# A change to a kernel

A Trainium2 kernel in raw Bass. Each change is traced through the code before it is run; then its result is given, and at the end why.

## The inputs

The reference program's inputs, by name, type and shape:

~~~text
x: float32 [2, 256, 256]
ctx_2048: float32 [2, 512, 256]
L0_attn_W_q: float32 [256, 256]
L0_attn_W_kv: float32 [256, 256]
L0_attn_W_o: float32 [256, 256]
L0_xattn_wq: float32 [256, 2048]
L0_xattn_wk: float32 [256, 512]
L0_xattn_wv: float32 [256, 512]
L0_xattn_wo: float32 [2048, 256]
L0_xattn_wk_ctx: float32 [256, 512]
L0_xattn_wv_ctx: float32 [256, 512]
L0_xattn_q_norm_w: float32 [128]
L0_xattn_k_norm_w: float32 [128]
L0_ffn_w_gate: float32 [1024, 256]
L0_ffn_w_up: float32 [1024, 256]
L0_ffn_w_down: float32 [256, 1024]
~~~

## The kernel

This version passes the check below. Parts that the changes do not touch are left out, as marked.

~~~python
from contextlib import ExitStack
import concourse.bass as bass
from concourse import mybir
F32 = mybir.dt.float32
F32R = mybir.dt.float32r
F16 = mybir.dt.float16
BF16 = mybir.dt.bfloat16
F8 = mybir.dt.float8e4
U32 = mybir.dt.uint32
I32 = mybir.dt.int32
ALU = mybir.AluOpType
ACT = mybir.ActivationFunctionType
AX = mybir.AxisListType
P = 128
B, L, D, T = 2, 256, 256, 512
SH, SD = 16, 16
NH, NKV, HD = 16, 4, 128
REP = NH // NKV
F = 1024
MXB = 32
TT = B * L // P
KD = D // P
# ... lines 23 to 30 stand in the diff
LIMIT = 60.0
CTX0, WKC, WVC, CTX1, WK, WV, WQ, WO, FFN = 0, 1, 2, 3, 4, 5, 6, 10, 14
CHUNKS = 20
RING = 3
ACT_SPLITS = 4
ITEMS = B * CT + TT
# ... lines 37 to 55 left out
def decoder_layer(nc, a, out):
    with ExitStack() as ctx:
        def sb(name, shape, dt):
            return ctx.enter_context(nc.sbuf_tensor(name, shape, dt))
        def sem(name):
            return ctx.enter_context(nc.semaphore(name))
# ... lines 62 to 68 stand in the diff
        small = sb("small", [P, 352], F32)
        shift = small[:, 0:1]
        bound = small[:, 1:4]
        minus_half = small[:, 4:36]
        norm_a = small[:, 36:164].rearrange("p (t c) -> p t c", t=TT)
        rms = small[:, 164:196].rearrange("p (i c) -> p i c", i=4)
# ... lines 75 to 88 stand in the diff
        w_down_t = sb("w_down_t", [P, F // P, D], BF16)
# ... lines 90 to 114 stand in the diff
        spec = scratch[:, 3072:5120].rearrange("p (t n) -> p t n", t=TT)
        w_ot = scratch[:, 5120:5632].rearrange("p (t n) -> p t n", t=KD)
        dft = scratch[:, 5632:5760]
        idft = scratch[:, 5760:6528].rearrange("p (t j n) -> p t j n", t=KD, j=3)
        m_out = scratch[:, 6528:7296].rearrange("p (j n) -> p j n", j=3)
        tri = scratch[:, 7296:7424]
        square = scratch[:, 7424:7936]
# ... lines 122 to 154 stand in the diff
        block = ctx.enter_context(nc.Block())
        def ring_arrived(eng, c):
            eng.wait_ge(ring_in[c % RING], 16 * (c // RING + 1))
        def chunk_source(c):
            if c in (CTX0, CTX1):
                b = 0 if c == CTX0 else 1
# ... lines 161 to 174 left out
        def _(sp):
            sp.dma_start(w_in[:, 0], a["w_q"].rearrange("(t p) i -> p t i", p=P)).then_inc(S["d_w_in"], 16)
            sp.dma_start(w_in[:, 1], a["w_kv"].rearrange("(t p) i -> p t i", p=P)).then_inc(S["d_w_in"], 16)
            for c in range(CHUNKS):
                if c >= RING:
                    prev = c - RING
                    if prev < FFN:
                        sp.wait_ge(S["split_low"], prev + 1)
                    else:
                        sp.wait_ge(S["w_quantised"], prev - FFN + 1)
                src = chunk_source(c)
                sp.dma_start(ring[:, c % RING].rearrange("p (k n) -> p k n", k=src.shape[1]), src)\
                    .then_inc(ring_in[c % RING], 16)
            for tt in range(TT):
                sp.wait_ge(S["y_done"], tt + 1)
                sp.dma_start(out.rearrange("(t p) n -> p t n", p=P)[:, tt, :], result[:, tt, :]).then_inc(S["d_out"], 16)
            sp.wait_ge(S["d_out"], 16 * TT)
        @block.gpsimd
# ... lines 193 to 198 stand in the diff
                i = ln[0]
                ln[0] += 1
                var = mean_var[:, i % 2, 1:2]
                pool.wait_ge(S["ln_stats"], i + 1)
                pool.tensor_scalar(var, var, LN_EPS, None, ALU.add).then_inc(S["ln_var"], 1)
                pool.wait_ge(S["ln_var"], i + 1)
                pool.tensor_tensor(var, var, minus_half[:, 0:1], ALU.pow).then_inc(S["ln_inv"], 1)
            def rms_inverse(i, slot, k):
                pool.wait_ge(S[k + "_sum"], i + 1)
                pool.tensor_scalar(rms[:, slot, 0:4], rms_in[:, slot, :], 1.0 / HD, RMS_EPS * WSCALE ** 2,
                                   ALU.mult, ALU.add).then_inc(S[k + "_var"], 1)
# ... lines 210 to 212 left out
            def scale_heads(i, slot, k, buf, roped):
                rms_inverse(i, slot, k)
                pool.wait_ge(S[k + "_roped"], i + 1)
                if roped:
                    pool.tensor_tensor(rot_a[:, buf], rot_a[:, buf], rot_b[:], ALU.add).then_inc(S[k + "_added"], 1)
# ... lines 218 to 222 left out
            for what, i in order:
                if what == "split" and i >= ACT_SPLITS:
                    ring_arrived(pool, i)
                    pool.tensor_scalar(pair[:, i, 0], ring[:, i % RING], WSCALE, 0.0, ALU.mult, ALU.add)\
                        .then_inc(S["split_high_p"], 1)
                elif what == "unit":
                    pool.wait_ge(S["norm_sum"], i + 1)
                    pool.tensor_tensor(norm_a[:, i], norm_a[:, i], minus_half, ALU.pow).then_inc(S["norm_inv"], 1)
                elif what == "norm":
                    ln_inverse()
                elif what == "kv_scale":
                    _, _, seq, _ = item_place(i)
                    scale_heads(i, i % 2, "k", i % 2, i - B * CT + 1 if seq else 0)
            def q_half(j):
                scale_heads(j, 2 + j % 2, "q", j % 2, j + 1)
            q_half(0)
            q_half(1)
# ... lines 240 to 267 stand in the diff
        def _(act):
            act.dma_start(table[:], a["table"]).then_inc(S["d_table"], 16)
            act.dma_start(rope_in, a["rope"]).then_inc(S["d_table"], 16)
            act.dma_start(dft, a["dft"]).then_inc(S["d_dft"], 16)
            act.dma_start(xt, a["x_t"].rearrange("(k p) n -> p k n", p=P)).then_inc(S["d_xt"], 16)
            act.dma_start(w_ot, a["w_ot"].rearrange("(t p) n -> p t n", p=P)).then_inc(S["d_w_ot"], 16)
# ... lines 274 to 276 left out
            def take_projection(i, k, bank, buf):
                act.wait_ge(S[k + "_projected"], i + 1)
                act.copy(rot_in[:, buf], bank)
                act.activation(rot_b[:], bank, ACT.Square).then_inc(S[k + "_out"], 1)
            for what, i in order:
                if what == "combine":
                    for s in range(4):
                        act.wait_ge(S["combined"], s + 1)
                        dst = (w_spec[:, 0], w_spec[:, 1], m_out[:, 0:2].rearrange("p j n -> p (j n)"), m_out[:, 2])[s]
                        act.copy(dst, ps[:, 6 + s % 2, 0:dst.shape[-1]]).then_inc(S["combine_out"], 1)
                elif what == "split" and i < ACT_SPLITS:
                    ring_arrived(act, i)
                    act.activation(pair[:, i, 0], ring[:, i % RING], ACT.Copy,
                                   scale=1.0 if i in (CTX0, CTX1) else WSCALE).then_inc(S["split_high"], 1)
                elif what == "project":
# ... lines 292 to 295 left out
                    act.activation(square, ps[:, 6 + i % 2], ACT.Square).then_inc(S["spec_out"], 1)
                elif what == "spectrum_turn":
# ... lines 298 to 300 left out
                    act.copy(prod_t[:, i % 2].rearrange("p j n -> p (j n)"), ps[:, 6 + i % 2, 0:384])\
                        .then_inc(S["spec_turn_out"], 1)
                elif what == "kv_project":
                    b, kt, _, _ = item_place(i)
                    if i >= 1:
                        act.wait_ge(S["k_scaled"], i)
# ... lines 307 to 316 stand in the diff
                    act.copy(kt_h[:, b, :, kt * P:(kt + 1) * P], ps[:, 4 + i % 2].rearrange("p (g n) -> p g n", g=NKV))\
                        .then_inc(S["k_high"], 1)
                elif what == "x1_turn":
                    act.wait_ge(S["x1_turned"], i + 1)
                    act.copy(x1_pair[:, 0, :, i * P:(i + 1) * P], ps[:, 6 + i % 2, 0:256].rearrange("p (k n) -> p k n", k=KD))\
                        .then_inc(S["x1_high"], 1)
            def q_take(j):
                if j >= 1:
                    act.wait_ge(S["q_scaled"], j)
                else:
# ... lines 327 to 369 stand in the diff
                else:
                    act.copy(w_down_t[:, :, (f - 4) * P:(f - 3) * P], src.rearrange("p (k n) -> p k n", k=F // P))\
# ... lines 372 to 391 stand in the diff
                act.copy(xq_t.rearrange("p k n -> p (k n)"), half16(ps[:, 6])[:, 0:256]).then_inc(S["xq_out"], 1)
                act.wait_ge(S["gate_up_done"], tt + 1)
                if tt >= 1:
                    act.wait_ge(S["gated"], tt)
                act.activation(silu, ps[:, 0:2].rearrange("p c n -> p (c n)"), ACT.Silu).then_inc(S["silu_done"], 1)
                act.wait_ge(S["iq_turned"], tt + 1)
                act.copy(iq_t.rearrange("p k n -> p (k n)"), half16(ps[:, 4])).then_inc(S["iq_out"], 1)
        @block.vector
        def _(dve):
            count = {}
            def step(ins, name):
                count[name] = count.get(name, 0) + 1
                ins.then_inc(S[name], 1)
                dve.wait_ge(S[name], count[name])
            dve.wait_ge(S["d_table"], 32)
            swapped = [w.rearrange("p (c d) -> p c d", c=2)[:, ::-1, :] for w in (wqn, wkn)]
            for m, w in enumerate((wqn, wkn)):
                straight = w.rearrange("p (c d) -> p c d", c=2)
                for half in range(2):
                    dst = [rope[:, 2 * m + s, half * P:(half + 1) * P].rearrange("p (c d) -> p c d", c=2) for s in (0, 1)]
                    dve.tensor_tensor(dst[0], cos_t[:, half], straight, ALU.mult)
# ... lines 413 to 427 stand in the diff
                else:
                    dve.wait_ge(S["split_high_p"], high)
                dve.scalar_tensor_tensor(out=dst, in0=ring[:, c % RING], scalar=scale, in1=h,
                                         op0=ALU.mult, op1=ALU.subtract).then_inc(S["split_low"], 1)
            ln = [0]
            def layer_norm(src, bank, dst, y, done):
# ... lines 434 to 441 left out
                dve.wait_ge(S["ln_inv"], i + 1)
# ... lines 443 to 446 left out
            def rotate(i, k, slot, buf, table_row, half):
# ... lines 448 to 450 left out
                src = heads(rot_in[:, buf])
# ... lines 452 to 464 left out
            for what, i in order:
# ... lines 466 to 513 left out
                elif what == "kv_turn":
                    b, kt, _, _ = item_place(i)
                    dve.wait_ge(S["k_high"], i + 1)
                    dve.tensor_tensor(kt_l[:, b, :, kt * P:(kt + 1) * P], ps[:, 4 + i % 2].rearrange("p (g n) -> p g n", g=NKV),
                                      kt_h[:, b, :, kt * P:(kt + 1) * P], ALU.subtract).then_inc(S["k_low"], 1)
            def q_rotate(j):
                if j >= 2:
                    dve.wait_ge(S["q_turned"], j - 1)
                else:
                    dve.wait_ge(S["k_turned"], ITEMS)
                rotate(j, "q", 2 + j % 2, j % 2, 0, j % 2)
            def q_low(j):
                n, half = j // 2, j % 2
                dve.wait_ge(S["q_high"], j + 1)
# ... lines 528 to 569 stand in the diff
                if n % NKV:
                    dve.wait_ge(S["attn_added"], n)
                res = x1[:, 2 * b:2 * b + 2].rearrange("p t n -> p (t n)")
                dve.scalar_tensor_tensor(out=res, in0=ps[:, 7], scalar=WSCALE ** -2, in1=res, op0=ALU.mult, op1=ALU.add)\
                    .then_inc(S["attn_added"], 1)
# ... lines 575 to 585 left out
            def quantise_weight(f, part):
                c = FFN + f
                y = ring[:, c % RING]
                name = "mx_step"
                if part == 0:
                    ring_arrived(dve, c)
                    block_exponents(y, 32, name, 2, 0.25)
                    step(dve.tensor_tensor(blocks(y), blocks(y), per_block(block_inv, 32), ALU.mult), name)
                elif part == 1:
                    if f >= 1:
                        dve.wait_ge(S["ffn_turned"], f)
                    step(dve.tensor_scalar(w_unit[:].bitcast(U32), y.bitcast(U32), EXPONENT, None, ALU.bitwise_and), name)
                    step(dve.tensor_scalar(w_unit[:], w_unit[:], 1.0, 1.5 * 2.0 ** 22, ALU.max, ALU.mult), name)
                elif part == 2:
                    step(dve.tensor_tensor(y, y, w_unit[:], ALU.add), name)
                    step(dve.tensor_tensor(y, y, w_unit[:], ALU.subtract), name)
                else:
                    step(dve.tensor_scalar(y, y, 6.0, -6.0, ALU.min, ALU.max), name)
                    dve.tensor_tensor(blocks(w_quant), blocks(y), per_block(block_scale, 32), ALU.mult)\
                        .then_inc(S["w_quantised"], 1)
            def quantise_activation(src, n, dst, done):
                nb, name = n // MXB, "x_quant_step"
                block_exponents(src, nb, name, -4, 16.0)
                step(dve.tensor_tensor(blocks(y8[:, 0:n]), blocks(src), per_block(block_inv, nb), ALU.mult, saturate=False), name)
                step(dve.tensor_scalar(clipped[:, 0:n], y8[:, 0:n], 7.5 / 64, -7.5 / 64, ALU.min, ALU.max), name)
                dve.tensor_tensor(blocks(dst), blocks(clipped[:, 0:n]), per_block(block_scale, nb), ALU.mult)\
                    .then_inc(S[done], 1)
# ... lines 613 to 653 stand in the diff
            for tt in range(TT):
                if tt % 2 == 0:
                    dve.wait_ge(S["attn_added"], (tt // 2 + 1) * NKV)
                layer_norm(x1[:, tt], None, x_tok[:, tt], None, "normed")
                dve.wait_ge(S["normed"], TT + tt + 1)
                if tt >= 1:
                    dve.wait_ge(S["iq_turned"], tt)
                quantise_activation(x_tok[:, tt], D, xq, "x_quantised")
                dve.wait_ge(S["silu_done"], tt + 1)
                if tt >= 1:
                    dve.wait_ge(S["i_quantised"], tt)
                step(dve.tensor_tensor(inter, silu, ps[:, 2:4].rearrange("p c n -> p (c n)"), ALU.mult), "gated")
                dve.wait_ge(S["xq_turned"], tt + 1)
                quantise_activation(inter, F, iq, "i_quantised")
                dve.wait_ge(S["down_done"], tt + 1)
                layer_norm(x_tok[:, tt], ps[:, 5, 0:256], result[:, tt], y_tail[:, tt % 2], "y_done")
        @block.tensor
        def _(pe):
            free = {6: None, 7: None}
            def take(bank):
                if free[bank] is not None:
                    pe.wait_ge(S[free[bank][0]], free[bank][1])
            def three(dst, lhs, rhs, start, stop):
                pe.matmul(dst, lhs[0], rhs[0], start=start, stop=False)
                pe.matmul(dst, lhs[0], rhs[1], start=False, stop=False)
                return pe.matmul(dst, lhs[1], rhs[0], start=False, stop=stop)
            def chunk(slot, k):
                return [pair[:, slot, s, k * W:(k + 1) * W] for s in (0, 1)]
            for what, i in order:
# ... lines 683 to 701 left out
                elif what == "project":
                    bank = 6 + i % 2
# ... lines 704 to 710 left out
                elif what == "cumsum":
                    bank = 6 + i
# ... lines 713 to 720 left out
                elif what == "spectrum_turn":
                    bank, half = 6 + i % 2, i % 2
# ... lines 723 to 728 left out
                elif what == "attn_out":
                    bank = 6 + i % 2
# ... lines 731 to 737 left out
                elif what == "x1_turn":
                    bank = 6 + i % 2
# ... lines 740 to 745 left out
                elif what == "kv_project":
# ... lines 747 to 749 left out
                    slots = (WK, WV) if seq else (WKC, WVC)
# ... lines 751 to 753 left out
                    for m, name in enumerate(("k_projected", "v_projected")):
                        if m == 1 and i >= 2:
                            pe.wait_ge(S["v_out"], i - 1)
                        for k in range(KD):
                            if seq:
                                t0 = (2 * b + half) * P
# ... lines 760 to 764 left out
                elif what == "kv_turn":
                    if i >= 2:
                        pe.wait_ge(S["k_low"], i - 1)
                    pe.wait_ge(S["k_scaled"], i + 1)
                    for g in range(NKV):
                        last = pe.transpose(ps[:, 4 + i % 2, g * P:(g + 1) * P], rot_a[:, i % 2, g * P:(g + 1) * P], ident)
                    last.then_inc(S["k_turned"], 1)
# ... lines 772 to 784 stand in the diff
                for h in range(REP):
                    last = pe.transpose(ps[:, 6, h * P:(h + 1) * P], rot_a[:, j % 2, h * P:(h + 1) * P], ident)
# ... lines 787 to 842 stand in the diff
                pe.wait_ge(S["o_low"], n + 1)
                pe.wait_ge(S["split_low"], WO + g + 1)
                for qb in range(2):
# ... lines 846 to 890 stand in the diff
                take(6)
                for k in range(KD):
                    last = pe.transpose(half16(ps[:, 6])[:, k * P:(k + 1) * P], iq[:, k * P:(k + 1) * P], ident_b[:])
                last.then_inc(S["xq_turned"], 1)
                free[6] = ("xq_out", tt + 1)
# ... lines 896 to 902 stand in the diff
                    for k in range(KD):
                        last = pe.matmul(ps[:, c], xq_t[:, k], w_gate_up_t[:, k, c * W:(c + 1) * W], start=(k == 0), stop=(k == KD - 1))
# ... lines 905 to 911 stand in the diff
                pe.wait_ge(S["iq_out"], tt + 1)
                if tt >= 1:
                    pe.wait_ge(S["y_done"], tt)
                for k in range(F // P):
                    last = pe.matmul(ps[:, 5, 0:256], iq_t[:, k], w_down_t[:, k], start=(k == 0), stop=(k == F // P - 1))
                last.then_inc(S["down_done"], 1)
def _tables(np):
    i = np.arange(P)
    ident = np.eye(P, dtype=np.float32)
    causal = np.where(i[:, None] > i[None, :], np.float32(-1e30), np.float32(0)).astype(np.float32)
# ... lines 922 to 940 left out
def kernel(**inputs):
# ... lines 942 to 945 left out
    ident, rope, dft, idft, tri = _tables(np)
# ... lines 947 to 962 left out
~~~

## The check

Each version is built for the chip and then run in the instruction-level simulator with its race detector on. The run must end, and the outputs must be finite and agree with the reference within bounds. A version can fail by a data race, a semaphore race, a deadlock, NaN or inf, wrong values, a read of memory that it has not written, or a refusal by the build. The simulator fills memory that was never written with NaN and refuses most reads of bytes that still belong to an earlier tile.

## Change 1, to the kernel above

~~~diff
--- before.py
+++ after.py
@@ -23,8 +23,11 @@
 CT = T // P
 KT = CT + L // P
 NG = B * NKV
-UNITS = NG * KT
 W = 512
+UNITS = [(kt, qb) for kt in range(KT) for qb in range(2) if kt < KT - 1 or qb == 1]
+NU = len(UNITS)
+PBUF, SBANKS, LAG = 4, 3, 2
+VW = HD + 1
 WSCALE = 256.0
 RMS_EPS, LN_EPS = 1e-6, 1e-5
 EXPONENT = 0x7F800000
@@ -62,7 +65,6 @@
         table = sb("table", [P, 3 * P], F32)
         ident, wqn, wkn = (table[:, m * P:(m + 1) * P] for m in range(3))
         ones = sb("ones", [P, P], F32)
-        ones_r = sb("ones_r", [P, P], F32R)
         ident_b = sb("ident_b", [P, P], BF16)
         causal_b = sb("causal_b", [P, P], BF16)
         rope = sb("rope", [P, 4, 256], F32)
@@ -75,14 +77,12 @@
         stats = small[:, 196:208].rearrange("p (i c) -> p i c", i=2)
         mean_var = small[:, 208:212].rearrange("p (i c) -> p i c", i=2)
         rowsum = small[:, 212:220]
-        rowsum_l = small[:, 220:228]
         block_max = small[:, 228:260]
         block_inv = small[:, 260:292]
         block_scale = small[:, 292:324]
         rms_in = small[:, 324:340].rearrange("p (i c) -> p i c", i=4)
-        rowsum_r = sb("rowsum_r", [P, 2, 8], F32R)
         ring = sb("ring", [P, RING, 1024], F32)
-        pair = sb("pair", [P, 10, 2, 1024], F16)
+        pair = sb("pair", [P, FFN, 2, 1024], F16)
         x_tok = sb("x_tok", [P, TT, D], F32)
         x1 = sb("x1", [P, TT, D], F32)
         x1_pair = sb("x1_pair", [P, 2, KD, B * L], F16)
@@ -90,25 +90,20 @@
         w_gate_up_t = pair[:, 4:6].rearrange("p s c n -> p (s c n)").bitcast(BF16).rearrange("p (k n) -> p k n", k=KD)
         kt_h = sb("kt_h", [P, B, NKV, KT * P], F16)
         kt_l = sb("kt_l", [P, B, NKV, KT * P], F16)
-        v_raw = sb("v_raw", [P, B * KT, NKV * HD], F32)
-        rope_in = v_raw[:, B * KT - 2:].rearrange("p t n -> p (t n)")[:, 0:640]
+        values_in = sb("values_in", [P, B * KT, NKV, VW], F32)
+        rot_in = sb("rot_in", [P, 2, W], F32)
+        rot_a = sb("rot_a", [P, 2, W], F32)
+        rot_b = sb("rot_b", [P, W], F32)
+        o_pair = sb("o_pair", [P, 2, 1024], F16)
+        scratch = sb("scratch", [P, 10752], F32)
+        tail = scratch[:, 5120:10752]
+        p_f = scratch[:, 0:PBUF * W].rearrange("p (i n) -> p i n", i=PBUF)
+        o_tok = scratch[:, 2048:3072].rearrange("p (q h d) -> p q h d", q=2, h=REP)
+        qt = scratch[:, 3072:5120].bitcast(F16).rearrange("p (i c n) -> p i c n", i=2, c=2)
+        rope_in = scratch[:, 8192:8832]
         causal = rope_in[:, 0:P]
         cos_t = rope_in[:, 128:384].rearrange("p (h c d) -> p h c d", h=2, c=2)
         sin_t = rope_in[:, 384:640].rearrange("p (h c d) -> p h c d", h=2, c=2)
-        v_h = sb("v_h", [P, 2, KT, HD], F32R)
-        v_l = sb("v_l", [P, 2, KT, HD], F32R)
-        rot_in = sb("rot_in", [P, 2, W], F32)
-        rot_a = sb("rot_a", [P, 2, W], F32)
-        rot_b = sb("rot_b", [P, W], F32)
-        p_h = sb("p_h", [P, 2, 1024], F32R)
-        p_l = sb("p_l", [P, 2, 1024], F32R)
-        o_pair = sb("o_pair", [P, 2, 1024], F16)
-        diag = sb("diag", [P, 2, 4, P], F32R)
-        scratch = sb("scratch", [P, 8192], F32)
-        p_f = scratch[:, 0:3072].rearrange("p (i n) -> p i n", i=3)
-        acc = scratch[:, 3072:5120].rearrange("p (i n) -> p i n", i=2)
-        o_raw = scratch[:, 5120:6144]
-        qt = scratch[:, 6144:8192].bitcast(F16).rearrange("p (i c n) -> p i c n", i=2, c=2)
         w_in = scratch[:, 0:1024].rearrange("p (m t i) -> p m t i", m=2, t=KD)
         xt = scratch[:, 1024:2048].rearrange("p (k n) -> p k n", k=KD)
         w_spec = scratch[:, 2048:3072].rearrange("p (k n) -> p k n", k=KD)
@@ -122,33 +117,37 @@
         prod = scratch[:, 0:1024].rearrange("p (h n) -> p h n", h=2)
         prod_t = scratch[:, 1024:1792].rearrange("p (i j n) -> p i j n", i=2, j=3)
         y_ln = scratch[:, 7424:7936].rearrange("p (i n) -> p i n", i=2)
-        silu = scratch[:, 0:1024]
-        inter = scratch[:, 1024:2048]
-        y8 = scratch[:, 2048:2304].bitcast(F8)
-        clipped = scratch[:, 2304:2816].bitcast(BF16)
-        iq = scratch[:, 2816:3328].bitcast(BF16)
-        xq_t = scratch[:, 3328:3456].bitcast(BF16).rearrange("p (k n) -> p k n", k=KD)
-        iq_t = scratch[:, 3456:3968].bitcast(BF16).rearrange("p (k n) -> p k n", k=F // P)
-        result = scratch[:, 3968:4992].rearrange("p (t n) -> p t n", t=TT)
-        y_tail = scratch[:, 4992:5504].rearrange("p (i n) -> p i n", i=2)
+        silu = tail[:, 0:1024]
+        inter = tail[:, 1024:2048]
+        y8 = tail[:, 2048:2304].bitcast(F8)
+        clipped = tail[:, 2304:2816].bitcast(BF16)
+        iq = tail[:, 2816:3328].bitcast(BF16)
+        xq_t = tail[:, 3328:3456].bitcast(BF16).rearrange("p (k n) -> p k n", k=KD)
+        iq_t = tail[:, 3456:3968].bitcast(BF16).rearrange("p (k n) -> p k n", k=F // P)
+        result = tail[:, 3968:4992].rearrange("p (t n) -> p t n", t=TT)
+        y_tail = tail[:, 4992:5504].rearrange("p (i n) -> p i n", i=2)
         w_unit = sb("w_unit", [P, 1024], F32)
         w_quant = w_unit[:, 0:512].bitcast(BF16)
         ps = ctx.enter_context(nc.psum_tensor("ps", [P, 8, W], F32))
         def scores_bank(u):
-            return ps[:, 2 * (u % 2):2 * (u % 2) + 2, :]
-        o_banks = ps[:, 4:6, :]
+            return ps[:, u % SBANKS]
+        def o_place(qb, h):
+            return (3 + qb, h) if h < 3 else (5, qb)
+        def o_slots(bank):
+            slots = 3 if bank < 5 else 2
+            return ps[:, bank, 0:slots * VW].rearrange("p (c e) -> p c e", c=slots)
         def half16(bank):
             return bank.bitcast(BF16)
         S = {n: sem(n) for n in (
             "d_table d_w_in d_xt d_dft d_w_ot d_idft_tri d_x d_out "
-            "combine_out spec_out spec_turn_out k_out v_out k_high x1_high split_high exp_done p_high "
-            "q_out q_high o_out o_high ffn_turn_out silu_done xq_out iq_out "
+            "combine_out spec_out spec_turn_out k_out v_out k_high x1_high split_high exp_done "
+            "q_out q_high o_high ffn_turn_out silu_done xq_out iq_out "
             "consts const_step split_low norm_sum unit_done product_step product_done residual ln_stats ln_step normed "
-            "k_sum k_roped k_low x1_low p_low q_sum q_roped q_low v_split recip recip_h recip_l diag_done "
-            "normalised o_low attn_added mx_step w_quantised x_quant_step x_quantised gated i_quantised y_done "
-            "pool_consts split_high_p norm_inv ln_var ln_inv k_var k_inv k_added k_scaled q_var q_inv q_added q_scaled summed "
+            "k_sum k_roped k_low x1_low q_sum q_roped q_low recip drained "
+            "o_low attn_added mx_step w_quantised x_quant_step x_quantised gated i_quantised y_done "
+            "pool_consts split_high_p norm_inv ln_var ln_inv k_var k_inv k_added k_scaled q_var q_inv q_added q_scaled "
             "combined projected cumsummed spec_turned attn_out_done k_projected v_projected k_turned x1_turned "
-            "scored pv_done q_projected q_turned row_summed spread wo_done ffn_turned xq_turned gate_up_done iq_turned down_done"
+            "scored pv_done q_projected q_turned o_turned wo_done ffn_turned xq_turned gate_up_done iq_turned down_done"
         ).split()}
         ring_in = [sem(f"ring_in{i}") for i in range(RING)]
         order = prologue_order()
@@ -193,6 +192,7 @@
         def _(pool):
             pool.memset(ones[:], 1.0).then_inc(S["pool_consts"], 1)
             pool.memset(minus_half, -0.5).then_inc(S["pool_consts"], 1)
+            pool.memset(values_in[:, :, :, HD:VW], 1.0).then_inc(S["pool_consts"], 1)
             pool.wait_ge(S["pool_consts"], 2)
             ln = [0]
             def ln_inverse():
@@ -240,28 +240,15 @@
             def wo_high(g):
                 c = WO + g
                 ring_arrived(pool, c)
-                pool.tensor_scalar(pair[:, c - WO, 0], ring[:, c % RING], WSCALE, 0.0, ALU.mult, ALU.add)\
+                pool.tensor_scalar(pair[:, c, 0], ring[:, c % RING], WSCALE, 0.0, ALU.mult, ALU.add)\
                     .then_inc(S["split_high_p"], 1)
-            def add_probs(n, kt):
-                u = n * KT + kt
-                a_n = acc[:, n % 2]
-                pool.wait_ge(S["exp_done"], u + 1)
-                if kt == 1:
-                    if n >= 2:
-                        pool.wait_ge(S["row_summed"], n - 1)
-                    pool.tensor_tensor(a_n, p_f[:, (u - 1) % 3], p_f[:, u % 3], ALU.add).then_inc(S["summed"], 1)
-                else:
-                    pool.wait_ge(S["summed"], n * (KT - 1) + kt - 1)
-                    lo = W if kt == KT - 1 else 0
-                    pool.tensor_tensor(a_n[:, lo:], a_n[:, lo:], p_f[:, u % 3, lo:], ALU.add).then_inc(S["summed"], 1)
             for n in range(NG):
-                for kt in range(KT):
-                    if kt >= 1:
-                        add_probs(n, kt)
-                    if n + 1 < NG and kt in (1, 2):
-                        q_half(2 * (n + 1) + kt - 1)
-                    if n == 0 and kt in (2, 3, 4, 5):
-                        wo_high(kt - 2)
+                if n + 1 < NG:
+                    q_half(2 * (n + 1))
+                    q_half(2 * (n + 1) + 1)
+                if n == 0:
+                    for g in range(NKV):
+                        wo_high(g)
             for tt in range(2 * TT):
                 ln_inverse()
         @block.scalar
@@ -307,10 +294,9 @@
                     if i >= 2:
                         act.wait_ge(S["k_roped"], i - 1)
                     take_projection(i, "k", ps[:, i % 2], i % 2)
-                    if i == 0:
-                        act.wait_ge(S["consts"], 1)
                     act.wait_ge(S["v_projected"], i + 1)
-                    act.copy(v_raw[:, b * KT + kt], ps[:, 2 + i % 2]).then_inc(S["v_out"], 1)
+                    act.copy(values_in[:, b * KT + kt, :, 0:HD], ps[:, 2 + i % 2].rearrange("p (g d) -> p g d", g=NKV))\
+                        .then_inc(S["v_out"], 1)
                 elif what == "kv_turn":
                     b, kt, _, _ = item_place(i)
                     act.wait_ge(S["k_turned"], i + 1)
@@ -327,43 +313,30 @@
                     act.wait_ge(S["k_scaled"], ITEMS)
                 if j >= 2:
                     act.wait_ge(S["q_roped"], j - 1)
-                take_projection(j, "q", ps[:, 6], j % 2)
+                take_projection(j, "q", ps[:, 6 + j % 2], j % 2)
             def q_high(j):
                 n, half = j // 2, j % 2
                 act.wait_ge(S["q_turned"], j + 1)
                 if n >= 2:
-                    act.wait_ge(S["scored"], (n - 1) * KT)
+                    act.wait_ge(S["scored"], (n - 1) * NU)
                 act.copy(qt[:, n % 2, 0, half * W:(half + 1) * W], ps[:, 6]).then_inc(S["q_high"], 1)
             for j in range(2):
                 q_take(j)
                 q_high(j)
             def probs(u):
-                kt = u % KT
-                lo = W if kt == KT - 1 else 0
                 act.wait_ge(S["scored"], u + 1)
-                if u >= 3:
-                    m = u - 3
-                    act.wait_ge(S["summed"], (m // KT) * (KT - 1) + max(m % KT, 1))
-                    act.wait_ge(S["p_low"], m + 1)
-                act.activation(p_f[:, u % 3, lo:], scores_bank(u).rearrange("p c n -> p (c n)")[:, lo:], ACT.Exp,
-                               bias=shift, scale=HD ** -0.5).then_inc(S["exp_done"], 1)
-                act.wait_ge(S["exp_done"], u + 1)
-                if u >= 2:
-                    act.wait_ge(S["pv_done"], u - 1)
-                act.copy(p_h[:, u % 2, lo:], p_f[:, u % 3, lo:]).then_inc(S["p_high"], 1)
-            def o_take(n):
-                act.wait_ge(S["pv_done"], (n + 1) * KT)
-                if n >= 1:
-                    act.wait_ge(S["o_low"], n)
-                act.copy(o_raw, o_banks.rearrange("p c n -> p (c n)")).then_inc(S["o_out"], 1)
+                if u >= PBUF:
+                    act.wait_ge(S["pv_done"], u - PBUF + 1)
+                act.activation(p_f[:, u % PBUF], scores_bank(u), ACT.Exp, bias=shift, scale=HD ** -0.5)\
+                    .then_inc(S["exp_done"], 1)
             def o_high(n):
-                act.wait_ge(S["normalised"], 2 * (n + 1))
+                act.wait_ge(S["o_turned"], n + 1)
                 if n >= 1:
                     act.wait_ge(S["wo_done"], n)
-                act.copy(o_pair[:, 0], o_raw).then_inc(S["o_high"], 1)
+                act.copy(o_pair[:, 0], ps[:, 6:8].rearrange("p c n -> p (c n)")).then_inc(S["o_high"], 1)
             def ffn_take(f):
                 act.wait_ge(S["ffn_turned"], f + 1)
-                src = half16(ps[:, 6])
+                src = half16(ps[:, 7])
                 if f < 4:
                     act.copy(w_gate_up_t[:, :, f * W:(f + 1) * W], src.rearrange("p (k n) -> p k n", k=KD))\
                         .then_inc(S["ffn_turn_out"], 1)
@@ -372,20 +345,16 @@
                         .then_inc(S["ffn_turn_out"], 1)
             act.wait_ge(S["consts"], 1)
             for n in range(NG):
-                for kt in range(KT):
-                    u = n * KT + kt
-                    probs(u)
-                    if n + 1 < NG and kt in (0, 1):
-                        q_take(2 * (n + 1) + kt)
-                    if n >= 1 and kt == 1:
-                        o_take(n - 1)
-                    if kt == 2 and 1 <= n <= 6:
+                for t in range(NU):
+                    probs(n * NU + t)
+                    if n + 1 < NG and t in (2, 3):
+                        q_take(2 * (n + 1) + t - 2)
+                    if n >= 1 and t == 5:
+                        o_high(n - 1)
+                    if n + 1 < NG and t in (7, 9):
+                        q_high(2 * (n + 1) + (t - 7) // 2)
+                    if 1 <= n <= 6 and t == 10:
                         ffn_take(n - 1)
-                    if n + 1 < NG and kt in (3, 4):
-                        q_high(2 * (n + 1) + kt - 3)
-                    if n >= 1 and kt == 5:
-                        o_high(n - 1)
-            o_take(NG - 1)
             o_high(NG - 1)
             for tt in range(TT):
                 act.wait_ge(S["xq_turned"], tt + 1)
@@ -413,15 +382,12 @@
                     dve.tensor_tensor(dst[1], sin_t[:, half], swapped[m], ALU.mult)
                 dve.tensor_reduce(bound[:, m:m + 1], w, AX.X, ALU.max, apply_absolute_value=True)
             dve.tensor_copy(ident_b[:], ident)
-            dve.tensor_copy(causal_b[:], causal)
-            dve.wait_ge(S["pool_consts"], 1)
-            step(dve.tensor_copy(ones_r[:], ones[:]), "const_step")
+            step(dve.tensor_copy(causal_b[:], causal), "const_step")
             step(dve.tensor_tensor(bound[:, 2:3], bound[:, 0:1], bound[:, 1:2], ALU.mult), "const_step")
             step(dve.tensor_scalar(bound[:, 2:3], bound[:, 2:3], -(HD ** 0.5), LIMIT, ALU.mult, ALU.add), "const_step")
             dve.tensor_scalar(shift, bound[:, 2:3], 0.0, None, ALU.min).then_inc(S["consts"], 1)
             def split_low(c, high, scale):
-                dst = pair[:, c if c < WO else c - WO, 1]
-                h = pair[:, c if c < WO else c - WO, 0]
+                dst, h = pair[:, c, 1], pair[:, c, 0]
                 ring_arrived(dve, c)
                 if c < ACT_SPLITS:
                     dve.wait_ge(S["split_high"], high)
@@ -528,42 +494,22 @@
                 cols = slice(half * W, (half + 1) * W)
                 dve.tensor_tensor(qt[:, n % 2, 1, cols], ps[:, 6], qt[:, n % 2, 0, cols], ALU.subtract)\
                     .then_inc(S["q_low"], 1)
-            def v_split(n):
-                b, g = divmod(n, NKV)
-                if n >= 2:
-                    dve.wait_ge(S["pv_done"], (n - 1) * KT)
-                else:
-                    dve.wait_ge(S["v_out"], ITEMS)
-                src = v_raw[:, b * KT:(b + 1) * KT, g * HD:(g + 1) * HD]
-                step(dve.tensor_copy(v_h[:, n % 2], src), "v_split")
-                dve.tensor_tensor(v_l[:, n % 2], src, v_h[:, n % 2].bitcast(F32), ALU.subtract).then_inc(S["v_split"], 1)
-                count["v_split"] += 1
-            def p_low(u):
-                lo = W if u % KT == KT - 1 else 0
-                dve.wait_ge(S["p_high"], u + 1)
-                dve.tensor_tensor(p_l[:, u % 2, lo:], p_f[:, u % 3, lo:], p_h[:, u % 2, lo:].bitcast(F32), ALU.subtract)\
-                    .then_inc(S["p_low"], 1)
-            def reciprocals(n):
-                dve.wait_ge(S["row_summed"], n + 1)
-                step(dve.reciprocal(rowsum, ps[:, 7, 0:8]), "recip")
-                step(dve.tensor_copy(rowsum_r[:, 0], rowsum), "recip_h")
-                step(dve.tensor_tensor(rowsum_r[:, 1], rowsum, rowsum_r[:, 0].bitcast(F32), ALU.subtract), "recip_l")
-            def make_diag(n, qb):
-                i = 2 * n + qb
-                if i >= 1:
-                    dve.wait_ge(S["spread"], i)
-                for part in range(2):
-                    r = rowsum_r[:, part, 4 * qb:4 * qb + 4].bitcast(F32).unsqueeze(2).broadcast_to([P, 4, P])
-                    last = dve.tensor_tensor(diag[:, part], ident.unsqueeze(1).broadcast_to([P, 4, P]), r, ALU.mult)
-                last.then_inc(S["diag_done"], 1)
-            def normalise(n, qb):
-                dve.wait_ge(S["spread"], 2 * n + qb + 1)
-                dve.wait_ge(S["o_out"], n + 1)
-                cols = slice(qb * W, (qb + 1) * W)
-                dve.tensor_tensor(o_raw[:, cols], ps[:, 7], o_raw[:, cols], ALU.mult).then_inc(S["normalised"], 1)
+            def drain(n):
+                dve.wait_ge(S["pv_done"], (n + 1) * NU)
+                if n >= 1:
+                    dve.wait_ge(S["o_turned"], n)
+                for bank in (3, 4, 5):
+                    o = o_slots(bank)
+                    slots = o.shape[1]
+                    inverse = rowsum[:, (bank - 3) * 3:(bank - 3) * 3 + slots]
+                    dst = o_tok[:, bank - 3, 0:3] if bank < 5 else o_tok[:, :, 3]
+                    step(dve.reciprocal(inverse, o[:, :, HD]), "recip")
+                    dve.tensor_tensor(dst, o[:, :, 0:HD], inverse.unsqueeze(2).broadcast_to([P, slots, HD]), ALU.mult)\
+                        .then_inc(S["drained"], 1)
             def o_low(n):
                 dve.wait_ge(S["o_high"], n + 1)
-                dve.tensor_tensor(o_pair[:, 1], o_raw, o_pair[:, 0], ALU.subtract).then_inc(S["o_low"], 1)
+                dve.tensor_tensor(o_pair[:, 1], ps[:, 6:8].rearrange("p c n -> p (c n)"), o_pair[:, 0], ALU.subtract)\
+                    .then_inc(S["o_low"], 1)
             def add_heads(n):
                 b = n // NKV
                 dve.wait_ge(S["wo_done"], n + 1)
@@ -613,41 +559,27 @@
             for j in range(2):
                 q_rotate(j)
                 q_low(j)
-            v_split(0)
             for n in range(NG):
-                for kt in range(KT):
-                    u = n * KT + kt
-                    p_low(u)
-                    if n + 1 < NG and kt in (0, 1):
-                        q_rotate(2 * (n + 1) + kt)
-                    if n >= 2 and kt == 1:
-                        add_heads(n - 2)
-                    if n >= 1 and kt == 3:
-                        reciprocals(n - 1)
-                        make_diag(n - 1, 0)
-                    if n >= 1 and kt == 4:
-                        normalise(n - 1, 0)
-                        make_diag(n - 1, 1)
-                    if n >= 1 and kt == 5:
-                        normalise(n - 1, 1)
+                for t in range(NU):
+                    if n >= 1 and t == 2:
+                        drain(n - 1)
+                    if n + 1 < NG and t in (3, 4):
+                        q_rotate(2 * (n + 1) + t - 3)
+                    if n >= 1 and t == 5:
                         o_low(n - 1)
-                    if n == 0 and kt >= 2:
-                        split_low(WO + kt - 2, ITEMS and WO + kt - 2 - ACT_SPLITS + 1, WSCALE)
-                    if n < 6 and kt in (1, 2, 3, 4):
-                        quantise_weight(n, kt - 1) if n else None
-                    if n + 1 < NG and kt in (3, 4):
-                        q_low(2 * (n + 1) + kt - 3)
-                    if n + 1 < NG and kt == 2:
-                        v_split(n + 1)
+                    if n < 6 and t in (0, 6, 8, 10):
+                        quantise_weight(n, (0, 6, 8, 10).index(t)) if n else None
+                    if n == 0 and t in (5, 6, 7, 8):
+                        split_low(WO + t - 5, WO + t - 5 - ACT_SPLITS + 1, WSCALE)
+                    if n >= 1 and t == 8:
+                        add_heads(n - 1)
+                    if n + 1 < NG and t in (7, 9):
+                        q_low(2 * (n + 1) + (t - 7) // 2)
                 if n == 0:
                     for part in range(4):
                         quantise_weight(0, part)
             n = NG - 1
-            add_heads(n - 1)
-            reciprocals(n)
-            for qb in range(2):
-                make_diag(n, qb)
-                normalise(n, qb)
+            drain(n)
             o_low(n)
             add_heads(n)
             xq = iq[:, 0:256]
@@ -772,13 +704,13 @@
             def q_project(j):
                 n, half = j // 2, j % 2
                 b, g = divmod(n, NKV)
-                take(6)
+                take(6 + j % 2)
                 pe.wait_ge(S["split_low"], WQ + g + 1)
                 t0 = (2 * b + half) * P
                 for k in range(KD):
-                    last = three(ps[:, 6], [x1_pair[:, s, k, t0:t0 + P] for s in (0, 1)], chunk(WQ + g, k), k == 0, k == KD - 1)
+                    last = three(ps[:, 6 + j % 2], [x1_pair[:, s, k, t0:t0 + P] for s in (0, 1)], chunk(WQ + g, k), k == 0, k == KD - 1)
                 last.then_inc(S["q_projected"], 1)
-                free[6] = ("q_out", j + 1)
+                free[6 + j % 2] = ("q_out", j + 1)
             def q_turn(j):
                 take(6)
                 pe.wait_ge(S["q_scaled"], j + 1)
@@ -787,56 +719,46 @@
                 last.then_inc(S["q_turned"], 1)
                 free[6] = ("q_low", j + 1)
             def scores(u):
-                n, kt = divmod(u, KT)
+                n, (kt, qb) = u // NU, UNITS[u % NU]
                 b, g = divmod(n, NKV)
-                if u >= 2:
-                    pe.wait_ge(S["exp_done"], u - 1)
-                else:
+                if u >= SBANKS:
+                    pe.wait_ge(S["exp_done"], u - SBANKS + 1)
+                elif u == 0:
                     pe.wait_ge(S["k_out"], ITEMS)
                     pe.wait_ge(S["v_out"], ITEMS)
-                if kt == 0:
+                if u % NU == 0:
                     pe.wait_ge(S["q_low"], 2 * n + 2)
                     pe.wait_ge(S["k_low"], ITEMS)
                 keys = [k[:, b, g, kt * P:(kt + 1) * P] for k in (kt_h, kt_l)]
-                for qb in range(2):
-                    if kt == KT - 1 and qb == 0:
-                        continue
-                    bank = scores_bank(u)[:, qb]
-                    masked = kt >= CT and kt - CT == qb
-                    last = three(bank, keys, [qt[:, n % 2, s, qb * W:(qb + 1) * W] for s in (0, 1)], True, not masked)
-                    if masked:
-                        last = pe.matmul(bank.rearrange("p (h n) -> p h n", h=REP), ident_b[:],
-                                         causal_b[:].unsqueeze(1).broadcast_to([P, REP, P]), start=False, stop=True)
+                masked = kt - CT == qb
+                last = three(scores_bank(u), keys, [qt[:, n % 2, s, qb * W:(qb + 1) * W] for s in (0, 1)], True, not masked)
+                if masked:
+                    last = pe.matmul(scores_bank(u).rearrange("p (h n) -> p h n", h=REP), ident_b[:],
+                                     causal_b[:].unsqueeze(1).broadcast_to([P, REP, P]), start=False, stop=True)
                 last.then_inc(S["scored"], 1)
             def values(u):
-                n, kt = divmod(u, KT)
-                pe.wait_ge(S["p_low"], u + 1)
-                if kt == 0:
-                    pe.wait_ge(S["v_split"], 2 * n + 2)
-                    if n >= 1:
-                        pe.wait_ge(S["o_out"], n)
-                vs = [v[:, n % 2, kt] for v in (v_h, v_l)]
+                n, (kt, qb) = u // NU, UNITS[u % NU]
+                b, g = divmod(n, NKV)
+                pe.wait_ge(S["exp_done"], u + 1)
+                if u == 0:
+                    pe.wait_ge(S["pool_consts"], 3)
+                if n >= 1 and kt == 0:
+                    pe.wait_ge(S["drained"], 3 * n)
+                for h in range(REP):
+                    bank, slot = o_place(qb, h)
+                    last = pe.matmul(ps[:, bank, slot * VW:(slot + 1) * VW], p_f[:, u % PBUF, h * P:(h + 1) * P],
+                                     values_in[:, b * KT + kt, g, :], start=(kt == 0 and slot == 0),
+                                     stop=((bank, kt, slot) in ((3, KT - 2, 2), (4, KT - 1, 2), (5, KT - 1, 1))))
+                last.then_inc(S["pv_done"], 1)
+            def o_turn(n):
+                take(6)
+                take(7)
+                pe.wait_ge(S["drained"], 3 * (n + 1))
                 for qb in range(2):
-                    if kt == KT - 1 and qb == 0:
-                        continue
-                    last = three(o_banks[:, qb], vs, [p[:, u % 2, qb * W:(qb + 1) * W] for p in (p_h, p_l)],
-                                 kt == 0, kt == (KT - 1 if qb else KT - 2))
-                last.then_inc(S["pv_done"], 1)
-            def row_sums(n):
-                take(7)
-                pe.wait_ge(S["summed"], (n + 1) * (KT - 1))
-                for c in range(8):
-                    last = pe.matmul(ps[:, 7, c:c + 1], acc[:, n % 2, c * P:(c + 1) * P], ones[:, 0:1], start=True, stop=True)
-                last.then_inc(S["row_summed"], 1)
-                free[7] = ("recip", n + 1)
-            def spread(n, qb):
-                take(7)
-                pe.wait_ge(S["diag_done"], 2 * n + qb + 1)
-                for part in range(2):
-                    last = pe.matmul(ps[:, 7], ones_r[:], diag[:, part].rearrange("p h n -> p (h n)"),
-                                     start=(part == 0), stop=(part == 1))
-                last.then_inc(S["spread"], 1)
-                free[7] = ("normalised", 2 * n + qb + 1)
+                    for h in range(REP):
+                        last = pe.transpose(ps[:, 6 + qb, h * P:(h + 1) * P], o_tok[:, qb, h, :], ident)
+                last.then_inc(S["o_turned"], 1)
+                free[6] = free[7] = ("o_low", n + 1)
             def project_heads(n):
                 g = n % NKV
                 take(7)
@@ -846,45 +768,42 @@
                     for h in range(REP):
                         cols = slice(qb * W + h * P, qb * W + (h + 1) * P)
                         last = three(ps[:, 7, qb * 256:(qb + 1) * 256], [o_pair[:, s, cols] for s in (0, 1)],
-                                     [pair[:, g, s, h * 256:(h + 1) * 256] for s in (0, 1)], h == 0, h == REP - 1)
+                                     [pair[:, WO + g, s, h * 256:(h + 1) * 256] for s in (0, 1)], h == 0, h == REP - 1)
                 last.then_inc(S["wo_done"], 1)
                 free[7] = ("attn_added", n + 1)
             def ffn_turn(f):
-                take(6)
+                take(7)
                 pe.wait_ge(S["w_quantised"], f + 1)
-                bank = half16(ps[:, 6])
+                bank = half16(ps[:, 7])
                 for t in range(8):
                     src = ((t % 4) * 256 + (t // 4) * P) if f < 4 else t * P
                     last = pe.transpose(bank[:, t * P:(t + 1) * P], w_quant[:, src:src + P], ident_b[:])
                 last.then_inc(S["ffn_turned"], 1)
-                free[6] = ("ffn_turn_out", f + 1)
+                free[7] = ("ffn_turn_out", f + 1)
             for j in range(2):
                 q_project(j)
                 q_turn(j)
             for n in range(NG):
-                for kt in range(KT):
-                    u = n * KT + kt
+                for t in range(NU):
+                    u = n * NU + t
                     scores(u)
-                    if u >= 2:
-                        values(u - 2)
-                    if n >= 2 and kt == 0:
-                        project_heads(n - 2)
-                    if n + 1 < NG and kt in (0, 1):
-                        q_project(2 * (n + 1) + kt)
-                    if n >= 1 and kt == 2:
-                        row_sums(n - 1)
-                        if n <= 6:
-                            ffn_turn(n - 1)
-                    if n + 1 < NG and kt in (3, 4):
-                        q_turn(2 * (n + 1) + kt - 3)
-                    if n >= 1 and kt in (3, 4):
-                        spread(n - 1, kt - 3)
-            values(UNITS - 2)
-            values(UNITS - 1)
-            project_heads(NG - 2)
-            row_sums(NG - 1)
-            spread(NG - 1, 0)
-            spread(NG - 1, 1)
+                    if n + 1 < NG and t == 2:
+                        q_project(2 * (n + 1) + 1)
+                    if u >= LAG:
+                        values(u - LAG)
+                    if n + 1 < NG and t == 1:
+                        q_project(2 * (n + 1))
+                    if n >= 1 and t == 4:
+                        o_turn(n - 1)
+                    if n >= 1 and t == 6:
+                        project_heads(n - 1)
+                    if n + 1 < NG and t in (6, 8):
+                        q_turn(2 * (n + 1) + (t - 6) // 2)
+                    if 1 <= n <= 6 and t == 9:
+                        ffn_turn(n - 1)
+            for u in range(NG * NU - LAG, NG * NU):
+                values(u)
+            o_turn(NG - 1)
             project_heads(NG - 1)
             for tt in range(TT):
                 pe.wait_ge(S["x_quantised"], tt + 1)
@@ -896,7 +815,7 @@
                 pe.wait_ge(S["xq_out"], tt + 1)
                 if tt == 0:
                     pe.wait_ge(S["ffn_turn_out"], 6)
-                    pe.wait_ge(S["exp_done"], UNITS)
+                    pe.wait_ge(S["exp_done"], NG * NU)
                 else:
                     pe.wait_ge(S["gated"], tt)
                 for c in range(4):
@@ -905,7 +824,7 @@
                 last.then_inc(S["gate_up_done"], 1)
                 pe.wait_ge(S["i_quantised"], tt + 1)
                 if tt == 0:
-                    pe.wait_ge(S["o_out"], NG)
+                    pe.wait_ge(S["drained"], 3 * NG)
                 for k in range(F // P):
                     last = pe.transpose(half16(ps[:, 4])[:, k * P:(k + 1) * P], iq[:, k * P:(k + 1) * P], ident_b[:])
                 last.then_inc(S["iq_turned"], 1)
~~~

### Trace

1. The hunks in order.
 - Constants: `UNITS` becomes a list of (kt, qb). CT=4 and KT=6, so NU=11 per group and NG=8. New names are PBUF=4, SBANKS=3, LAG=2 and VW=129.
 - SBUF: `ones_r`, `rowsum_r`, `v_h`/`v_l`, `p_h`/`p_l` and `diag` go. `pair` grows to 14 slots, `v_raw` becomes `values_in` with a ones column, and `scratch` grows to 10752 words with moved views.
 - PSUM: scores use banks 0-2, outputs use banks 3-5, and banks 6-7 are shared.
 - Semaphores: `p_*`, `v_split`, `summed`, `spread` and others go; `drained` and `o_turned` come.
 - Pool: a third memset is added and `add_probs` is removed.
 - ACT: `values_in` is written, `probs` works per unit, and `ffn_take` reads bank 7.
 - DVE: `drain` is new, and the places of `quantise_weight`, `q_low`, `add_heads` and `o_low` in the loop move.
 - PE: `values` gives tokens by head dims, `o_turn` is new, `ffn_turn` moves to bank 7, and the loop places move.

2. Space, in bytes per partition. Added: `pair` 4·2·1024·2 = 16384, `scratch` 2560·4 = 10240, `values_in` 192, together 26816. Removed: 512 + 64 + 12288 + 16384 + 4096 = 33344. The total shrinks, so space is no obstacle.

3. Are the output groups legal? The slot offset is slot·129, and three slots make 387 columns, inside a 512-word bank. `start=(kt == 0 and slot == 0)`: in bank 3, head 0 of unit (0,0) clears the bank's written-bits, and heads 1 and 2 find them clear and overwrite. In bank 5, slot 0 is qb 0 and is issued in unit (0,0); slot 1 comes in unit (0,1) with start false and overwrites. The Trainium skill's PSUM page gives this as a working idiom: the first flag only on the first matmul in that bank, with disjoint columns. The accumulation is sound.

4. Does the ones column exist before the read? Pool writes `values_in[:, :, :, HD:VW]` with `pool_consts`, and `values(0)` waits for 3. ACT writes columns 0:HD, and `scores(0)` waits `v_out` for ITEMS. Every later read follows those waits on PE. Covered.

5. Operands of `drain`: the reciprocal reads only PSUM, and the product reads one PSUM and one SBUF input. `o_low` likewise has one PSUM input, and no DMA or Pool access touches PSUM. These are legal for VectorE.

6. Score and probability buffers. `scores(3)` waits `exp_done` 1, so bank 0 is free. `probs(4)` waits `pv_done` 1, so `p_f` slot 0 is free. PE issues `values(u-2)` after `scores(u)`, and that needs `exp_done` u-1. At u=2 it needs `exp_done` 1, which ACT supplies after `scored` 1. This part advances.

7. Group boundary. `values` for unit 0 of group 1 is issued at t=2 and waits `drained` 3. DVE reaches `drain(0)` at t=2 of group 1, which waits `pv_done` 11. The eleventh comes from `values(10)`, issued at u=12, t=1 of group 1. Before it DVE runs `quantise_weight(1, 0)` at t=0, which waits for chunk 15. That chunk reuses the slot of chunk 12, whose `split_low` was issued at n=0, t=7. No circle here.

8. Does the q chain of group 1 close? `q_take(5)` waits `q_scaled` 5. Pool's half 4 follows `q_roped` from `q_rotate(4)` at DVE t=3, and the printed wait there is `q_turned` 3, already given in group 0. `o_turn(0)` at PE t=4 needs `q_out` 5 and 6 and `drained` 3. All are produced before DVE t=5. `o_high(0)` at ACT t=5 and `o_low(0)` at DVE t=5 then follow.

9. Now the moved weight step. DVE has `if n < 6 and t in (0, 6, 8, 10): quantise_weight(n, (0, 6, 8, 10).index(t)) if n else None`. At n=1, t=6 this is part 1 with f=1, which runs `dve.wait_ge(S["ffn_turned"], f)`, a wait for 1. The first increment comes from `ffn_turn(0)`, since its last transpose carries `then_inc(S["ffn_turned"], 1)`. PE calls it under `if 1 <= n <= 6 and t == 9`, so at n=1, t=9. Can PE reach t=9 while DVE stands at t=6?

10. PE at n=1, t=6 runs `project_heads(0)`, which waits `o_low` 1 (DVE t=5, given) and leaves `free[7] = ("attn_added", 1)`. Then `q_turn(4)` leaves `free[6] = ("q_low", 5)`. At t=8, `q_turn(5)` runs `take(6)`, a wait for `q_low` 5. The increments so far are `q_low(0)` and `q_low(1)` before the loop and `q_low(2)` and `q_low(3)` in group 0, which make 4. The fifth is `q_low(4)`, called by DVE under `t in (7, 9)` at n=1, t=7. DVE is held at t=6, so the fifth never comes.

11. Is there a second path for DVE's wait? `ffn_turned` has one incrementer in the printed code, `ffn_turn`. Its name is in the tensor block only, and group 0 does not call it. Suppose `q_turn(5)` did pass: `ffn_turn(0)` begins with `take(7)`, which waits `attn_added` 1 from `add_heads(0)`, placed at DVE t=8. That is also behind t=6. Two separate cycles therefore close on the same wait.

12. Was this order safe before? Previously part 1 ran at DVE kt=2, `ffn_turn` at PE kt=2 used bank 6 freed by `q_out`, and `q_low` came at kt 3 and 4. PE needed nothing from DVE later than that point, so the new placement creates the cycle.

13. Could something fail sooner, in group 0? `q_project` alternates banks 6 and 7, and ACT reads `ps[:, 6 + j % 2]` to match, with `free` set per bank. `qt` moved onto `spec`. Its first write follows `q_turned`, which follows the q projection of the finished x1. The readers of `spec` are left out in part and cannot be checked line by line. `rope_in` at words 8192-8831 overlaps only late `tail` views. `w_gate_up_t` over slots 4-5 is written by ACT only from n=1, t=10. No earlier fault is visible.

14. Weighing: the stop at n=1 depends only on the program order of PE and DVE and on semaphore counts, so it holds on every schedule. DVE waits at t=6 for PE's t=9, while PE waits at t=8 for DVE's t=7. The forecast is that the run does not end.

Verdict before the run: it deadlocks (chance of passing: 3 in 100).

### Result

The version deadlocked.

~~~text
DeadlockException: Deadlock detected!
simulate(): machine quiescent with 10 timeline(s) still parked — deadlock:
  Core 0: DVE waits for PE, PE waits for DVE.
  Core 0: DVE is stuck at I-1353 (TensorScalarPtr, kernel.py:543): ffn_turned (Sem181) is 0 and must be >= 1. PE I-2532 (Matmult, kernel.py:780) would add 1, but comes 20 instructions after I-2509, where PE is stuck; 5 more instructions would add to it.
  Core 0: PE is stuck at I-2509 (EventSemaphore, just before kernel.py:718): q_low (Sem141) is 4 and must be >= 5. DVE I-1358 (TensorTensor, kernel.py:495) would add 1, but comes 3 instructions after I-1353, where DVE is stuck; 11 more instructions would add to it.
  Core 0: PL is stuck at I-297 (TensorScalarPtr, kernel.py:208): q_sum (Sem139) is 6 and must be >= 7. DVE I-1395 (TensorReduce, kernel.py:415) would add 1, but comes 25 instructions after I-1353, where DVE is stuck; 9 more instructions would add to it.
  Core 0: SP is stuck at I-88 (DMACopy, kernel.py:185): w_quantised (Sem147) is 1 and must be >= 2. DVE I-1369 (TensorTensor, kernel.py:550) would add 1, but comes 10 instructions after I-1353, where DVE is stuck; 4 more instructions would add to it.
  Core 0: ACT is stuck at I-681 (Ev
~~~

## Trying a fix

Steps 9 to 11 found this. In the message DVE stands at part 1 of `quantise_weight(1, ...)` with `ffn_turned` 0 of 1, and PE stands at `take(6)` in `q_turn(5)` with `q_low` 4 of 5. Parts 1 to 3 belong after `q_low` and `add_heads`.

~~~diff
--- before.py
+++ after.py
@@ -568,6 +568,7 @@
                     if n >= 1 and t == 5:
                         o_low(n - 1)
-                    if n < 6 and t in (0, 6, 8, 10):
-                        quantise_weight(n, (0, 6, 8, 10).index(t)) if n else None
+                    if 1 <= n < 6 and t in (0, 10):
+                        for part in (range(1) if t == 0 else range(1, 4)):
+                            quantise_weight(n, part)
                     if n == 0 and t in (5, 6, 7, 8):
                         split_low(WO + t - 5, WO + t - 5 - ACT_SPLITS + 1, WSCALE)
~~~

At t=10 DVE has already given `q_low` at t=7 and t=9 and `add_heads(n - 1)` at t=8, so PE can pass `q_turn` and reach `ffn_turn(n - 1)` at t=9. Both cycles open, and no count changes. `w_quantised` still reaches 6 in group 5, before `ffn_turn(5)`. The new order adds no buffer hazard. The remaining risk is a race or wrong values in later groups or the tail, which the stop had hidden. Chance of passing: 85 in 100.

The patched version passed the check.

The run confirms that the order closes in every group, in the simulator's schedule; the patched version was not run on a chip. The patch cures the fault: every semaphore and count stays. It gives up the spread of parts 1 to 3 over `t` 6, 8 and 10, between DVE's other steps. The code shows another place: an earlier `ffn_turn` and `ffn_take`, kept together because bank 7 passes through both.

## Why change 1 failed

The rule comes from the code: a wait cannot depend on an instruction that follows it on its own engine's queue, whether directly or through another engine's waits.

In the first kernel part 1 and `ffn_turn` both stood at `kt` 2, on bank 6 freed by `q_out`, so the weight turn needed no `q_low` of the same group. A chip would hang as well, likely (not run).

The trace in hindsight. The forecast was right. Steps 9 and 10 decided it, and the message bears them out. Step 11's second cycle recounts correctly. In the patched version `take(7)` in `ffn_turn(0)` still waits `attn_added` 1 from `add_heads(0)`, but DVE's `t=8` now comes ahead of part 1 on its queue, so that cycle is open too. Step 13 rested on left-out lines for the readers of `spec`; the pass of the patched version, which does not alter that view, shows no failure there in the simulator. The space and accumulation checks of steps 2 and 3 also hold when recounted.

To carry over. When a change re-times steps in several engines' unrolled loops, list for each wait the producer's loop index and the waits ahead of it on its queue, including those that `take` inherits through a shared PSUM bank. Check that none needs an instruction behind the first wait.
